# Graph transformer layer: neighbour gathers, linear attention, gated expert feed-forward network

A Trainium2 kernel in raw Bass, and a series of changes to it. Each change is traced through the code, then its result is given.

The kernel processes 12500 nodes as 25 tiles (`NG`) of 500 rows, each held as four groups of 125 partitions. Phase 1 normalises and transposes every tile, accumulates the key sums, and stores projected rows to the DRAM tables `table_xt` and `table_al`; `enter_phase2` makes an engine wait for `p1_pe`, `p1_act`, `p1_dve`, `p1_pool` and `tables`. Phase 2 is a software pipeline in which step i starts tile i (`a`), continues tile i - 1 (`b`) and finishes tile i - 2 (`c`). SP loads x and index tiles into two parity buffers, Pool gathers table rows by index, and PE, ACT and DVE do the matrix, activation and elementwise work. Each engine runs its own program, and counting semaphores order the engines against one another; `dma16` gives the count that the DMAs of one parity reach.

## The inputs

The reference program's inputs, by name, type and shape:

~~~text
x: float32 [12500, 256]
src: int32 [200000]
dst: int32 [200000]
L0_gnn_weight: float32 [256, 256]
L0_gnn_attn_l: float32 [4, 64]
L0_gnn_attn_r: float32 [4, 64]
L0_mix_Wq: float32 [256, 256]
L0_mix_Wk: float32 [256, 256]
L0_mix_Wv: float32 [256, 256]
L0_mix_Wm: float32 [256, 256]
L0_mix_W1: float32 [512, 512]
L0_mix_W2: float32 [512, 256]
L0_mix_g1: float32 [256]
L0_mix_b1: float32 [256]
L0_mix_g2: float32 [256]
L0_mix_b2: float32 [256]
L0_ffn_sW1: float32 [256, 256]
L0_ffn_sb1: float32 [256]
L0_ffn_sW2: float32 [256, 128]
L0_ffn_sb2: float32 [128]
L0_ffn_sW3: float32 [128, 256]
L0_ffn_sb3: float32 [256]
L0_ffn_eW1: float32 [4, 256, 128]
L0_ffn_eb1: float32 [4, 128]
L0_ffn_eW2: float32 [4, 128, 64]
L0_ffn_eb2: float32 [4, 64]
L0_ffn_eW3: float32 [4, 64, 256]
L0_ffn_eb3: float32 [4, 256]
L0_ffn_gW: float32 [256, 4]
L0_ffn_gb: float32 [4]
~~~

## The kernel

This version passes the check below. Parts that the changes do not touch are left out, as marked.

~~~python
from contextlib import ExitStack
import concourse.bass as bass
from concourse import mybir
F32 = mybir.dt.float32
F32R = mybir.dt.float32r
I32 = mybir.dt.int32
ALU = mybir.AluOpType
ACT = mybir.ActivationFunctionType
AXX = mybir.AxisListType.X
N_NODES = 12500
C = 256
HEADS, HEAD_CH = 4, 64
MIX_HEADS, MIX_CH = 8, 32
EXPERTS, TOPK = 4, 2
LN_EPS, ATT_EPS = 1e-5, 1e-6
P = 128
R = 125
T = 4
GR = R * T
NG = N_NODES // GR
CK = C // P
BANK = 512
XT_W = C + HEADS
XA_W = XT_W + HEADS
KX_W = C + 2
W_AT, W_TOTAL = {}, 0
for _name, _chunks, _cols in (("Wq", 2, 256), ("W1", 4, 512), ("W2", 4, 256), ("sW1", 2, 256), ("sW2", 2, 128),
                              ("sW3", 1, 256), ("eW1", 8, 128), ("eW2", 4, 128), ("eW3", 2, 256)):
    W_AT[_name] = (W_TOTAL, _cols)
    W_TOTAL += _chunks * _cols
SEMAPHORES = (
    "base", "den", "den_rows", "dx", "e1_lo", "e1_mm", "e1_relu", "e2_hi", "e2_lo", "e2_mm", "e2_relu", "e2g",
    "g_hi", "g_split", "gate_rows", "gates", "gath", "gb", "gnn", "gw", "h_lo", "h_mm", "h_relu", "hb_mm", "ident", "lg", "lg_mm", "lt_mm",
    "idx0", "idx1", "k_exp", "k_hi", "k_mm", "k_split", "kf", "kvT", "kv_mm", "kx", "kxT", "kxs", "kxt_mm", "mT",
    "mT_hi", "m_mm", "m_norm", "masks", "mt", "mv_m", "mv_x", "mv_x1", "mv_y", "mv_z", "out", "out_mm", "p1_act",
    "p1_dve", "p1_pe", "p1_pool", "q", "q_den", "q_exp", "q_mm", "qz", "qz_hi", "rs_m", "rs_x", "rs_x1", "rs_y",
    "rs_z", "s1_lo", "s1_mm", "s1_relu", "s2_lo", "s2_mm", "s2_relu", "scaleT", "scale_t", "soft_exp", "soft_sub",
    "st0", "st1", "t", "tab0", "tab1", "tables", "top_exp", "w2", "w2_mean", "w_first", "w_hi", "w_later", "w_lo",
    "w_split1", "x0", "x1", "x1T", "x1T_hi", "x1t", "xT", "xT_hi", "x_norm", "x_split", "xmid", "xn1", "xr_hi",
    "xr_ones", "xt2", "xt_mm", "xts", "y", "y0", "y1", "zT", "z_hi", "z_norm", "zeroed", "zt",
)
FIRST_LOADS, LATER_LOADS = 4, 29
def gps_layer(nc, A):
    ctx = ExitStack()
    with ctx:
        def sb(name, shape, dt=F32, stack=ctx):
            return stack.enter_context(nc.sbuf_tensor(name, shape, dt))
        S = {name: ctx.enter_context(nc.semaphore("s_" + name)) for name in SEMAPHORES}
        def due(count):
            return not isinstance(count, int) or count > 0
        table_xt = nc.dram_tensor("table_xt", [N_NODES, XT_W], F32)
        table_al = nc.dram_tensor("table_al", [N_NODES, HEADS], F32)
        xt_rows = table_xt.ap().rearrange("(g p j) n -> g p j n", p=R, j=T)
        al_rows = table_al.ap().rearrange("(g p j) n -> g p j n", p=R, j=T)
# ... lines 55 to 87 left out
        LX, LM, LY, LZ = (0, 4), 1, 2, 3
# ... lines 89 to 158 left out
        psum = ctx.enter_context(nc.psum_tensor("psum", [P, 8, BANK], F32))
        def colT(b, n=None):
            return psum[:, b, 0:GR] if n is None else psum[:, b:b + n, 0:GR]
        def rowt(b, j):
            return psum[0:R, b + j // 2, (j % 2) * C:(j % 2 + 1) * C]
        def rows4(b):
            return psum[0:R, b:b + 2, :].rearrange("p b (j n) -> p (b j) n", j=2)
        def wslice(t, name, chunk, lo=0, n=None):
            at, cols = W_AT[name]
            at += chunk * cols + lo
            return t[:, at:at + (cols if n is None else n)]
        def split_mm(pe, out, w, x, first, last):
            (wh, wl), (xh, xl) = w, x
            pe.matmul(out, wh, xh, start=first, stop=False)
            pe.matmul(out, wh, xl, start=False, stop=False)
            return pe.matmul(out, wl, xh, start=False, stop=last)
        block = ctx.enter_context(nc.Block())
        def steps(eng, step, first, last):
            turns = (last - first) // 2
            with eng.Fori(first, first + 2 * turns, 2) as i:
                step(i, first % 2)
                step(i + 1, (first + 1) % 2)
            for i in range(first + 2 * turns, last):
                step(i, i % 2)
        def dma16(v, par):
            return 16 * (v // 2 + 1) if isinstance(v, int) else 8 * (v - par) + 16
        def load_idx(sp, v, par):
            sp.dma_start(idx[par][:, 0, :], src_rows[v]).then_inc(S[f"idx{par}"], 16)
            sp.dma_start(idx[par][:, 1, :], dst_rows[v]).then_inc(S[f"idx{par}"], 16)
        def wr(name, chunks):
            at, cols = W_AT[name]
            return w_raw[:, at:at + chunks * cols].rearrange("p (c n) -> p c n", c=chunks)
        def rows_of(name):
            return A[name].rearrange("(c p) n -> p c n", p=P)
        def column(name):
            return A[name].rearrange("(c p) -> p c", p=P)
# ... lines 195 to 199 left out
        def enter_phase2(eng):
            eng.wait_ge(S["p1_pe"], 1)
            eng.wait_ge(S["p1_act"], 1)
            eng.wait_ge(S["p1_dve"], 1)
            eng.wait_ge(S["p1_pool"], 1)
            eng.wait_ge(S["tables"], 1)
        @block.sync
        def _(sp):
            def load_x(v, par, prefix):
                sp.dma_start(xb[par][:], x_rows[v]).then_inc(S[f"{prefix}{par}"], 16)
# ... lines 210 to 220 left out
            def load(to, of):
                sp.dma_start(to, of, allow_slow_non_contiguous=True).then_inc(S["w_later"], 16)
# ... lines 223 to 246 left out
            def phase1(v, par):
                if not isinstance(v, int) or v + 3 < NG:
                    sp.wait_ge(S["xn1"], T * (v + 2))
                    load_x(v + 3, 1 - par, "x")
                elif v + 2 <= NG:
                    sp.wait_ge(S["xn1"], T * (v + 2))
                    load_x((v + 3) % 2, (v + 3) % 2, "y")
                    load_idx(sp, (v + 3) % 2, (v + 3) % 2)
                sp.wait_ge(S["xts"], 2 * (v + 1))
                sp.dma_start(xt_rows[v], xts[par][:, :, 0:XT_W]).then_inc(S[f"tab{par}"], 16)
                sp.dma_start(al_rows[v], xts[par][:, :, XT_W:XA_W]).then_inc(S[f"tab{par}"], 16)
            steps(sp, phase1, 0, NG - 5)
            for v in range(NG - 5, NG):
                phase1(v, v % 2)
            sp.wait_ge(S["tab0"], 32 * ((NG + 1) // 2))
            sp.wait_ge(S["tab1"], 32 * (NG // 2))
            sp.nop().then_inc(S["tables"], 1)
            enter_phase2(sp)
            sp.dma_start(gb_bc[:], A["L0_ffn_gb"].partition_broadcast(R)).then_inc(S["gw"], 16)
            def phase2(i, par, a=True, c=True, more=True):
                if a and more:
                    sp.wait_ge(S["gath"], 128 * (i + 1))
                    load_idx(sp, i + 2, par)
                if c:
                    if due(i - 1):
                        sp.wait_ge(S["out"], i - 1)
                    sp.dma_start(out_rows[i - 2], xmid[par][:]).then_inc(S[f"st{par}"], 16)
                if a and more:
                    sp.wait_ge(S["t"], i + 1)
                    load_x(i + 2, par, "y")
            phase2(0, 0, c=False)
            phase2(1, 1, c=False)
            steps(sp, phase2, 2, NG - 2)
            for i in range(NG - 2, NG + 2):
                phase2(i, i % 2, a=i < NG, more=False)
            sp.wait_ge(S["st0"], 16 * ((NG + 1) // 2))
            sp.wait_ge(S["st1"], 16 * (NG // 2))
        @block.tensor
        def _(pe):
            def transposes(src, b, done, norm=None, before=0):
                for j in range(T):
                    if norm is not None:
                        pe.wait_ge(S[norm], before + j + 1)
                    for c in range(CK):
                        last = pe.transpose(psum[:, b + c, j * R:(j + 1) * R], src[:, j, c * P:(c + 1) * P],
                                            ident[0:R, 0:R])
                last.then_inc(S[done], 1)
            def tile(t, c, j):
                return t[:, c, j * R:(j + 1) * R]
            def p1_transpose(v, par):
                if due(v):
                    pe.wait_ge(S["x1T"], v)
                transposes(xn1[par], 0, "x1t", "xn1", T * v)
            def p1_k(v, par):
                pe.wait_ge(S["x1T"], v + 1)
                if due(v):
                    pe.wait_ge(S["kf"], v)
                for j in range(T):
                    for c in range(CK):
                        last = split_mm(pe, rowt(2, j), (tile(x1T_hi[par], c, j), tile(x1T_lo[par], c, j)),
                                        (wk_hi[:, c, :], wk_lo[:, c, :]), c == 0, c == CK - 1)
                last.then_inc(S["k_mm"], 1)
            def p1_table(v, par, pair):
                if due(2 * v + pair):
                    pe.wait_ge(S["xts"], 2 * v + pair)
                for j in (2 * pair, 2 * pair + 1):
                    for c in range(CK):
                        last = split_mm(pe, psum[0:R, 4 + j % 2, 0:XA_W],
                                        (tile(x1T_hi[par], c, j), tile(x1T_lo[par], c, j)),
                                        (wx_hi[:, c, :], wx_lo[:, c, :]), c == 0, c == CK - 1)
                last.then_inc(S["xt_mm"], 1)
            def p1_kx(v, par, pair, first=False, last=False):
# ... lines 319 to 327 left out
                if pair == 1:
                    end.then_inc(S["kx"], 1)
            def phase1(v, par, kx=True, more=True):
                p1_k(v, par)
                if more:
                    p1_transpose(v + 1, 1 - par)
                for pair in range(2):
                    p1_table(v, par, pair)
                    if kx:
                        p1_kx(v - 1, 1 - par, pair, first=isinstance(v, int) and v == 1)
            def hidden(name, chunk, o, b, x, n=CK):
                for c in range(n):
                    last = split_mm(pe, colT(b), (wslice(w_hi, name, chunk + c, o * P, P),
                                                  wslice(w_lo, name, chunk + c, o * P, P)),
                                    (x[0][:, c, :], x[1][:, c, :]), c == 0, c == n - 1)
                return last
            def p2_transpose_x(i):
                transposes(row_n, 2, "xt2", "x_norm", T * i)
            def p2_q(i):
                pe.wait_ge(S["xT"], i + 1)
                for q in range(CK):
                    last = hidden("Wq", 0, q, 6 + q, (xT_hi, xT_lo))
                last.then_inc(S["q_mm"], 1)
            def p2_den(i):
                pe.wait_ge(S["q"], i + 1)
                for j in range(T):
                    for q in range(CK):
                        last = pe.matmul(psum[0:R, 6, j * MIX_HEADS:(j + 1) * MIX_HEADS], tile(qf, q, j),
                                         ksum_h[:, q, :], start=q == 0, stop=q == CK - 1)
                last.then_inc(S["den"], 1)
            pe.wait_ge(S["ident"], 1)
            p1_transpose(0, 0)
            pe.wait_ge(S["w_split1"], 1)
# ... lines 361 to 365 left out
            for o in range(4):
                for c in range(CK):
                    last = pe.matmul(psum[:, 0, o:o + 1], wslice(w_raw, "W1", 2 + c, o * P, P), b1_col[:, c:c + 1],
                                     start=c == 0, stop=c == CK - 1)
            last.then_inc(S["hb_mm"], 1)
            for pair in range(2):
                p1_kx(NG - 1, (NG - 1) % 2, pair, last=True)
# ... lines 373 to 391 left out
            def w1_part(half, o, b, x):
                for c in range(CK):
                    k = 2 * half + c
                    last = split_mm(pe, colT(b), (wslice(w_hi, "W1", k, o * P, P), wslice(w_lo, "W1", k, o * P, P)),
                                    (x[0][:, c, :], x[1][:, c, :]), k == 0, k == 3)
                return last
# ... lines 398 to 411 left out
            def phase2(i, par, a=True, b=True, c=True, started=False):
# ... lines 413 to 425 left out
                def logits_of_z():
                    for c in range(CK):
                        pe.matmul(colT(1), gate_w[:, c, 0, :], z_hi[:, c, :], start=c == 0, stop=False)
                        last = pe.matmul(colT(1), gate_w[:, c, 1, :], z_lo[:, c, :], start=False, stop=c == CK - 1)
                    return last
                def hidden_of_xn():
                    w1_part(0, 0, 4, xT)
                    w1_part(0, 1, 5, xT)
# ... lines 434 to 505 left out
                if c:
# ... lines 507 to 519 left out
                    for q in range(2):
                        last = pe.matmul(colT(4 + q), gate_sel[:, q, :], scaleT[:], start=True, stop=True)
                    last.then_inc(S["gb"], 1)
                if a:
                    if not c:
                        if b:
                            if due(4 * (i - 1) + 2):
                                pe.wait_ge(S["h_relu"], 4 * (i - 1) + 2)
                        hidden_of_xn()
                    pe.wait_ge(S["qz"], i + 1)
                    for j in range(T):
                        for q in range(CK):
# ... lines 532 to 556 left out
            p2_den(0)
            pe.wait_ge(S["g_split"], 1)
            phase2(0, 0, b=False, c=False, started=True)
            phase2(1, 1, c=False)
# ... lines 561 to 565 left out
        def _(act):
            def normalize(out, src, which, done):
                for j in range(T):
                    act.activation(out[:, j, :], src(j), ACT.Identity, bias=nm[which][:, j:j + 1],
                                   scale=rs[which][:, j:j + 1]).then_inc(S[done], 1)
            def p1_norm(v, par):
                act.wait_ge(S["rs_x1"], v + 1)
                if due(v - 1):
                    act.wait_ge(S["x1t"], v - 1)
                if due(v - 1):
                    act.wait_ge(S["x_split"], v - 1)
                normalize(xn1[par], lambda j: xb[par][:, j, :], LX[par], "xn1")
            def p1_copyT(v, par):
                act.wait_ge(S["x1t"], v + 1)
                if due(2 * (v - 1)):
                    act.wait_ge(S["xt_mm"], 2 * (v - 1))
                act.activation(x1T_hi[par][:], colT(0, 2), ACT.Copy).then_inc(S["x1T_hi"], 1)
            def phase1(v, par, more=2):
                act.wait_ge(S["k_mm"], v + 1)
                if due(v):
                    act.wait_ge(S["k_split"], v)
                act.activation(kf[:], rows4(2), ACT.Exp).then_inc(S["k_exp"], 1)
                if more >= 1:
                    p1_copyT(v + 1, 1 - par)
                for pair in range(2):
                    act.wait_ge(S["xt_mm"], 2 * v + pair + 1)
                    if pair == 0:
                        if due(2 * dma16(v - 2, par)):
                            act.wait_ge(S[f"tab{par}"], 2 * dma16(v - 2, par))
                    act.activation(xts[par][:, 2 * pair:2 * pair + 2, :], psum[0:R, 4:6, 0:XA_W],
                                   ACT.Copy).then_inc(S["xts"], 1)
                if more >= 2:
                    p1_norm(v + 2, par)
# ... lines 599 to 607 left out
                if v == NG - 2:
                    act.wait_ge(S["w2_mean"], 1)
                    for k in range(4):
                        act.activation(wslice(w_hi, "W2", k), wslice(w_raw, "W2", k), ACT.Identity,
                                       bias=w2_nmean[:, k:k + 1])
                if v == NG - 1:
                    for c in range(CK):
                        act.activation(wslice(w_hi, "W1", 2 + c), wslice(w_raw, "W1", 2 + c), ACT.Identity,
                                       scale=g1_col[:, c:c + 1])
                lo, hi = plain_parts[v - (NG - 3)]
                act.activation(w_hi[:, lo:hi], w_raw[:, lo:hi], ACT.Copy).then_inc(S["w_hi"], 1)
            def p2_norm_x(i, par):
                act.wait_ge(S["rs_x"], i + 1)
                normalize(row_n, lambda j: xb[par][:, j, :], LX[par], "x_norm")
            def p2_copy_xT(i):
                act.wait_ge(S["xt2"], i + 1)
                act.activation(xT_hi[:], colT(2, 2), ACT.Copy).then_inc(S["xT_hi"], 1)
            def p2_exp(i):
                act.wait_ge(S["q_mm"], i + 1)
                if due(i):
                    act.wait_ge(S["qz"], i)
                act.activation(qf[:], colT(6, 2), ACT.Exp).then_inc(S["q_exp"], 1)
            p2_norm_x(0, 0)
            p2_copy_xT(0)
            act.wait_ge(S["kxt_mm"], 1)
            act.activation(kxT[:], psum[:, 4:6, 0:C], ACT.Copy).then_inc(S["kxT"], 1)
            p2_exp(0)
            act.wait_ge(S["p1_pe"], 1)
            act.activation(g_hi[:], psum[:, 5, :].rearrange("p (q n) -> p q n", q=CK),
                           ACT.Copy).then_inc(S["g_hi"], 1)
            act.drain().then_inc(S["p1_act"], 1)
            def relu_split(out, hi, b, bias, count, mm, done):
                if due(count):
                    act.wait_ge(S[mm], count)
                act.activation(out, colT(b), ACT.Relu, bias=bias)
                act.activation(hi, colT(b), ACT.Relu, bias=bias).then_inc(S[done], 1)
            def copy_scales(i):
                act.wait_ge(S["scale_t"], i + 1)
                act.activation(scaleT[:], colT(7), ACT.Copy).then_inc(S["scaleT"], 1)
            def soft_exp(i, a, c):
                act.wait_ge(S["soft_sub"], i + 1)
                part = soft[:, 0 if c else 1:2 if a else 1, :, :]
                act.activation(part, part, ACT.Exp).then_inc(S["soft_exp"], 1)
            def phase2(i, par, a=True, b=True, c=True, started=False):
                if b:
                    if due(i):
                        act.wait_ge(S["mt"], i)
                    act.activation(mT_hi[:], colT(0, 2), ACT.Copy).then_inc(S["mT_hi"], 1)
                if a and not started:
                    if b:
# ... lines 658 to 669 left out
                for o in range(2):
# ... lines 671 to 673 left out
                    if c and o == 0:
                        if due(i - 1):
                            act.wait_ge(S["zt"], i - 1)
                        act.activation(z_hi[:], colT(0, 2), ACT.Copy).then_inc(S["z_hi"], 1)
                if b:
                    if due(2 * (i - 2)):
# ... lines 680 to 687 left out
                if c:
                    if due(i - 2):
                        act.wait_ge(S["s2_lo"], i - 2)
                    for o in range(2):
                        relu_split(relu[2][:, o, :], s1_hi[:, o, :], 5 if o == 0 else 0, s1_bias[:, o:o + 1],
                                   2 * (i - 2) + o + 1, "s1_mm", "s1_relu")
                        if o == 0:
                            act.wait_ge(S["lg_mm"], i - 1)
                            act.activation(logitsT[:], colT(1), ACT.Copy).then_inc(S["lg"], 1)
                if a and not started:
                    p2_exp(i)
                if c:
                    for e in range(EXPERTS):
                        if e == 0:
                            if b:
                                act.wait_ge(S["h_lo"], 2 * (i - 1) + 1)
                            else:
                                act.wait_ge(S["e2_lo"], i - 2)
                        if e == 2:
                            if b:
                                act.wait_ge(S["h_lo"], 2 * (i - 1) + 2)
                            else:
                                act.wait_ge(S["e1_lo"], 2 * (i - 2))
# ... lines 711 to 714 left out
                    if due(i - 1):
                        act.wait_ge(S["gates"], i - 1)
                    act.activation(top_e[:], soft[:, 0, :, :], ACT.Exp).then_inc(S["top_exp"], 1)
                if a:
                    copy_scales(i)
# ... lines 720 to 723 left out
                if a:
                    for q in range(CK):
                        act.wait_ge(S["q_den"], 2 * i + q + 1)
                        act.activation(z_hi[:, q, :], qf[:, q, :], ACT.Copy).then_inc(S["qz_hi"], 1)
                if c:
                    if due(2 * (i - 2) + 1):
# ... lines 730 to 755 left out
        def _(dve):
            tt, ts, stt = dve.tensor_tensor, dve.tensor_scalar, dve.scalar_tensor_tensor
            def stats(which, tiles, src):
                for j in tiles:
                    dve.bn_stats(bn[which % 4][:, j, :], src(j))
            def aggregate(which, done):
                dve.drain()
                for j in range(T):
                    last = dve.bn_aggr(mv[which][:, j, :], bn[which % 4][:, j, :])
                last.then_inc(S[done], 1)
            def p1_stats(v, par):
                dve.drain()
                if due(dma16(v, par)):
                    dve.wait_ge(S[f"x{par}"], dma16(v, par))
                if due(v - 1):
                    dve.wait_ge(S["rs_x1"], v - 1)
                stats(LX[par], range(T), lambda j: xb[par][:, j, :])
                aggregate(LX[par], "mv_x1")
# ... lines 774 to 788 left out
            def p1_lowT(v, par):
                dve.wait_ge(S["x1T_hi"], v + 1)
                tt(x1T_lo[par][:], colT(0, 2), x1T_hi[par][:], ALU.subtract).then_inc(S["x1T"], 1)
            def phase1(v, par, more=2):
                if more >= 2:
                    p1_stats(v + 2, par)
                if due(v - 1):
                    dve.wait_ge(S["kx"], v - 1)
                dve.wait_ge(S["xn1"], T * (v + 1))
                if isinstance(v, int) and v < 2:
                    dve.wait_ge(S["xr_ones"], 1)
                dve.tensor_copy(xr_hi[par][:, :, 0:C], xn1[par][:]).then_inc(S["xr_hi"], 1)
                dve.wait_ge(S["k_exp"], v + 1)
                ts(kf[:], kf[:], 1.0, None, ALU.min)
                if more >= 1:
                    p1_lowT(v + 1, 1 - par)
                dve.drain()
                stt(kf[:], rows4(2), 1.0, kf[:], ALU.add, ALU.max).then_inc(S["kf"], 1)
                dve.drain()
                dve.tensor_copy(k_hi[par][:], kf[:]).then_inc(S["k_hi"], 1)
# ... lines 809 to 814 left out
            def small_constants():
# ... lines 816 to 840 left out
                dve.drain()
                ts(w2_nmean[:], w2_nmean[:], -1.0 / C, None, ALU.mult).then_inc(S["w2_mean"], 1)
                tt(out_bias[64:64 + EXPERTS + 1, :], ob_raw[64:64 + EXPERTS + 1, :], ob_hi[64:64 + EXPERTS + 1, :],
                   ALU.subtract)
            def second_parts(n):
                dve.wait_ge(S["w_hi"], n + 1)
                lo, hi = plain_parts[n]
                tt(w_lo[:, lo:hi], w_raw[:, lo:hi], w_hi[:, lo:hi], ALU.subtract).then_inc(S["w_lo"], 1)
                if n == 1:
                    for k in range(4):
                        stt(wslice(w_lo, "W2", k), wslice(w_raw, "W2", k), w2_nmean[:, k:k + 1],
                            wslice(w_hi, "W2", k), ALU.add, ALU.subtract)
            def x_stats(v, par):
                if due(dma16(v, par)):
                    dve.wait_ge(S[f"y{par}"], dma16(v, par))
                if due(v - 1):
                    dve.wait_ge(S["rs_x"], v - 1)
                stats(LX[par], range(T), lambda j: xb[par][:, j, :])
                aggregate(LX[par], "mv_x")
            def p2_lowT(i):
                dve.wait_ge(S["xT_hi"], i + 1)
                tt(xT_lo[:], colT(2, 2), xT_hi[:], ALU.subtract).then_inc(S["xT"], 1)
            def p2_feature(i):
                dve.wait_ge(S["q_exp"], i + 1)
                ts(qf[:], qf[:], 1.0, None, ALU.min)
                dve.drain()
                stt(qf[:], colT(6, 2), 1.0, qf[:], ALU.add, ALU.max).then_inc(S["q"], 1)
            for v in range(NG - 3, NG):
                if v == NG - 1:
                    dve.wait_ge(S["rs_x1"], NG)
                    x_stats(0, 0)
                phase1(v, v % 2, more=NG - 1 - v)
                if v == NG - 3:
                    small_constants()
                else:
                    second_parts(v - (NG - 3) - 1)
            second_parts(2)
            dve.wait_ge(S["kx"], NG)
            dve.tensor_copy(kx[:], psum[:, 6:8, 0:KX_W]).then_inc(S["kxs"], 1)
            for c in range(CK):
                stt(wslice(w_lo, "W1", 2 + c), wslice(w_raw, "W1", 2 + c), g1_col[:, c:c + 1],
                    wslice(w_hi, "W1", 2 + c), ALU.mult, ALU.subtract)
            p2_lowT(0)
            dve.wait_ge(S["hb_mm"], 1)
            dve.tensor_copy(h_bias[:], psum[:, 0, 0:4])
            dve.drain()
            per = MIX_HEADS // CK
            for q in range(CK):
                ts(ksum_h[:, q, q * per:(q + 1) * per], head_mask[:, 0:P:MIX_CH], kx[:, q, C:C + 1], None, ALU.mult)
            dve.wait_ge(S["kv_mm"], 1)
            for q in range(CK):
                last = tt(kvT[:, q, :], psum[:, 1, q * P:(q + 1) * P], head_mask[:], ALU.mult)
            last.then_inc(S["kvT"], 1)
            p2_feature(0)
            dve.wait_ge(S["g_hi"], 1)
            tt(g_lo[:], psum[:, 5, :].rearrange("p (q n) -> p q n", q=CK), g_hi[:],
               ALU.subtract).then_inc(S["g_split"], 1)
            dve.drain().then_inc(S["p1_dve"], 1)
            def soft_chain_in(i, par, a, c):
                if a:
                    dve.wait_ge(S["gath"], 128 * (i + 1))
                    tt(soft[:, 1, :, :], ag[par][:], xg[par][:, :, C:C + HEADS], ALU.add)
                    dve.drain()
                if c:
                    dve.wait_ge(S["lt_mm"], i - 1)
                    rows = psum[0:R, 5, :].rearrange("p (j n) -> p j n", j=T)
                    tt(soft[:, 0, :, :], rows[:, :, EXPERTS:2 * EXPERTS],
                       gb_bc[:].unsqueeze(1).broadcast_to([R, T, EXPERTS]), ALU.add)
                    dve.drain()
                    tt(soft[:, 0, :, :], rows[:, :, 0:EXPERTS], soft[:, 0, :, :], ALU.add)
                if a:
                    stt(soft[:, 1, :, :], soft[:, 1, :, :], 0.01, soft[:, 1, :, :], ALU.mult, ALU.max)
                s, m = soft_views(a, c)
                dve.drain()
                dve.reduce_max(m, s, AXX)
                dve.drain()
                tt(s, s, m.unsqueeze(3).broadcast_to(s.shape), ALU.subtract).then_inc(S["soft_sub"], 1)
            def soft_views(a, c):
                lo, hi = (0 if c else 1), (2 if a else 1)
                return soft[:, lo:hi, :, :], soft_s[:, lo:hi, :]
            def soft_chain_out(i, a, c):
                s, m = soft_views(a, c)
                dve.wait_ge(S["soft_exp"], i + 1)
                dve.reduce_sum(m, s, AXX)
                dve.drain()
                dve.reciprocal(m, m)
                dve.drain()
                last = tt(s, s, m.unsqueeze(3).broadcast_to(s.shape), ALU.mult)
                if c:
                    last.then_inc(S["gates"], 1)
                dve.drain()
            def compare(i):
                g = soft[:, 0, :, :]
                for n, op in enumerate((ALU.is_ge, ALU.is_gt)):
                    tt(cmpb[:, :, :, n, :], g.unsqueeze(2).broadcast_to([R, T, EXPERTS, EXPERTS]),
                       g.unsqueeze(3).broadcast_to([R, T, EXPERTS, EXPERTS]), op)
                dve.drain()
                cm = cmpb[:].rearrange("p t e n j -> p t (e n j)")
                tt(cm, cm, beats[:].rearrange("p e n j -> p (e n j)").unsqueeze(1).broadcast_to(
                    [R, T, 2 * EXPERTS * EXPERTS]), ALU.mult)
                dve.drain()
                dve.reduce_sum(rank[:], cmpb[:].rearrange("p t e n j -> p t e (n j)"), AXX)
            def top_weights(i):
# ... lines 944 to 958 left out
                for at in (0, 64):
                    dve.tensor_copy(scale_rows[:, :, at:at + EXPERTS], top_hi[:])
                tt(scale_rows[:, :, 32:32 + EXPERTS], top_e[:], top_hi[:], ALU.subtract).then_inc(S["gate_rows"], 1)
            def one_over_den(i):
                dve.wait_ge(S["den"], i + 1)
                ts(rden[:], psum[0:R, 6, 0:T * MIX_HEADS].rearrange("p (j h) -> p j h", j=T), ATT_EPS, None, ALU.add)
                dve.drain()
                dve.reciprocal(rden[:], rden[:])
                dve.drain()
                dve.tensor_copy(rden_hi[:], rden[:])
                dve.drain()
                dve.tensor_copy(scale_rows[:, :, 8:8 + MIX_HEADS], rden_hi[:])
                tt(scale_rows[:, :, 40:40 + MIX_HEADS], rden[:], rden_hi[:], ALU.subtract).then_inc(S["den_rows"], 1)
            def y_stats_end(i):
                if due(2 * i):
                    dve.wait_ge(S["w2"], 2 * i)
                stats(LY, (2, 3), lambda j: rowt(0, j))
                aggregate(LY, "mv_y")
            def residual(v, par, tiles):
                for j in tiles:
                    last = stt(base[:, j, :], xb[par][:, j, :], rs1[par][:, j:j + 1], b2_bc[:], ALU.mult, ALU.add)
                if T - 1 in tiles:
                    last.then_inc(S["t"], 1)
            def graph_layer(v, par):
# ... lines 983 to 985 left out
                for h in range(HEADS):
# ... lines 987 to 993 left out
                    if h == HEADS - 1:
                        last.then_inc(S["gnn"], 1)
                    dve.drain()
            def phase2(i, par, a=True, b=True, c=True, more=True, started=False):
                if b:
                    residual(i - 1, 1 - par, (0,))
                    if due(i):
                        dve.wait_ge(S["mT_hi"], i)
                    tt(mT_lo[:], colT(0, 2), mT_hi[:], ALU.subtract).then_inc(S["mT"], 1)
                    graph_layer(i - 1, 1 - par)
                if c:
# ... lines 1005 to 1047 left out
                if a:
                    if due(i):
                        dve.wait_ge(S["rs_m"], i)
                    for pair in range(2):
                        dve.wait_ge(S["m_mm"], 2 * i + pair + 1)
# ... lines 1053 to 1060 left out
                if b:
                    if due(i):
                        dve.wait_ge(S["rs_y"], i)
                    if due(dma16(i - 3, 1 - par)):
                        dve.wait_ge(S[f"st{1 - par}"], dma16(i - 3, 1 - par))
                    for j in range(T):
                        last = stt(xmid[1 - par][:, j, :], rowt(0, j), rs[LY][:, j:j + 1], g2_bc[:],
# ... lines 1068 to 1070 left out
                    if due(i):
                        dve.wait_ge(S["base"], i)
                    tt(xmid[1 - par][:], xmid[1 - par][:], base[:], ALU.add).then_inc(S["xmid"], 1)
                    dve.drain()
                    if due(i - 1):
# ... lines 1076 to 1082 left out
                if c:
                    if due(i - 1):
                        dve.wait_ge(S["out_mm"], i - 1)
                    tt(xmid[par][:], xmid[par][:], rows4(2), ALU.add).then_inc(S["out"], 1)
            enter_phase2(dve)
            dve.wait_ge(S["masks"], 1)
            phase2(0, 0, b=False, c=False, started=True)
            phase2(1, 1, c=False)
            dve.wait_ge(S["gw"], 16)
            phase2(2, 0)
            steps(dve, phase2, 3, NG - 1)
# ... lines 1094 to 1097 left out
        def _(pool):
            ptt, pts = pool.tensor_tensor, pool.tensor_scalar
            def rstd(which, mvs, count, done, plus_one=None):
                if due(count):
                    pool.wait_ge(S[mvs], count)
                ptt(veps[which][:], mv[which][:, :, 1], eps[:], ALU.add)
                pts(nmean[which][:], mv[which][:, :, 0], -1.0, None, ALU.mult)
                pool.drain()
                ptt(rs[which][:], veps[which][:], neg_half[:], ALU.pow)
                pool.drain()
                if plus_one is not None:
                    pts(plus_one[:], rs[which][:], 1.0, None, ALU.add)
                ptt(nm[which][:], nmean[which][:], rs[which][:], ALU.mult).then_inc(S[done], 1)
# ... lines 1111 to 1114 left out
            pool.affine_select(out=ident[:], in_=ident[:], compare_op=ALU.not_equal, fill=1.0, base=0,
                               pattern=[[-1, P]], channel_multiplier=1).then_inc(S["ident"], 1)
            rstd(LX[0], "mv_x1", 1, "rs_x1")
            pool.memset(ew2_raw, 0.0)
# ... lines 1119 to 1125 left out
            def p1_rstd(v, par):
                if due(T * (v - 1)):
                    pool.wait_ge(S["xn1"], T * (v - 1))
                rstd(LX[par], "mv_x1", v + 1, "rs_x1")
            def phase1(v, par, more=True):
                if more:
                    p1_rstd(v + 2, par)
                pool.wait_ge(S["xr_hi"], v + 1)
                if due(v - 1):
                    pool.wait_ge(S["kx"], v - 1)
                ptt(xr_lo[par][:, :, 0:C], xn1[par][:], xr_hi[par][:, :, 0:C], ALU.subtract).then_inc(S["x_split"], 1)
                pool.wait_ge(S["k_hi"], v + 1)
                ptt(k_lo[par][:], kf[:], k_hi[par][:], ALU.subtract).then_inc(S["k_split"], 1)
            p1_rstd(1, 1)
            phase1(0, 0)
            pool.memset(beats[:], 1.0)
            pool.memset(scale_rows[:], 0.0)
            pool.drain()
            for at in (0, 64):
                pool.memset(scale_rows[:, :, at + EXPERTS:at + EXPERTS + 1], 1.0)
            for n, sign in ((0, 1), (1, -1)):
                last = pool.affine_select(out=beats[:, :, n, :], in_=beats[:, :, n, :], compare_op=ALU.is_gt, fill=0.0,
                                          base=0, pattern=[[sign, EXPERTS], [-sign, EXPERTS]], channel_multiplier=0)
            last.then_inc(S["masks"], 1)
            phase1(1, 1)
            steps(pool, phase1, 2, NG - 3)
            def rs_of_x(v, par):
                if due(2 * dma16(v, par)):
                    pool.wait_ge(S[f"idx{par}"], 2 * dma16(v, par))
                if due(v - 1):
                    pool.wait_ge(S["t"], v - 1)
                if due(v - 1):
                    pool.wait_ge(S["gnn"], v - 1)
                rstd(LX[par], "mv_x", v + 1, "rs_x", plus_one=rs1[par])
            for v in range(NG - 3, NG):
                if v == NG - 1:
                    pool.wait_ge(S["xn1"], T * NG)
                    rs_of_x(0, 0)
                phase1(v, v % 2, more=v + 2 < NG)
            pool.drain().then_inc(S["p1_pool"], 1)
            def gathers(par):
                for j in range(T):
                    pool.indirect_dma_start(xg[par][:, j, :], None, table_xt.ap(), bass.IndirectOffsetOnAxis(
                        idx[par][:, 1, j:j + 1], 0)).then_inc(S["gath"], 16)
                    pool.indirect_dma_start(ag[par][:, j, :], None, table_al.ap(), bass.IndirectOffsetOnAxis(
                        idx[par][:, 0, j:j + 1], 0)).then_inc(S["gath"], 16)
            def low(out, src, hi, done):
                ptt(out, src, hi, ALU.subtract).then_inc(S[done], 1)
            def phase2(i, par, a=True, b=True, c=True, more=True):
                if a:
                    gathers(par)
                if b:
                    for n in range(2):
                        if due(4 * (i - 1) + 2 * n + 2):
                            pool.wait_ge(S["h_relu"], 4 * (i - 1) + 2 * n + 2)
                        low(h_lo[:, 2 * n:2 * n + 2, :], relu[n][:], h_hi[:, 2 * n:2 * n + 2, :], "h_lo")
                if c:
                    if due(2 * (i - 1)):
                        pool.wait_ge(S["s1_relu"], 2 * (i - 1))
                    low(s1_lo[:], relu[2][:], s1_hi[:], "s1_lo")
                if b:
                    if due(i):
                        pool.wait_ge(S["t"], i)
                    if due(i):
                        pool.wait_ge(S["gnn"], i)
                    bv = base[:].rearrange("p j (h d) -> p j h d", h=HEADS)
                    ptt(bv, bv, gnn[:].unsqueeze(2).broadcast_to([R, T, HEADS, HEAD_CH]),
                        ALU.add).then_inc(S["base"], 1)
                if c:
                    for n in range(2):
                        if due(4 * (i - 2) + 2 * n + 2):
                            pool.wait_ge(S["e1_relu"], 4 * (i - 2) + 2 * n + 2)
                        low(e1_lo[:, 2 * n:2 * n + 2, :], relu[n][:], e1_hi[:, 2 * n:2 * n + 2, :], "e1_lo")
                if a and more:
                    rs_of_x(i + 1, 1 - par)
                if b:
                    if due(i - 1):
                        pool.wait_ge(S["y"], i - 1)
                    rstd(LY, "mv_y", i, "rs_y")
                if c:
                    if due(i - 1):
                        pool.wait_ge(S["s2_relu"], i - 1)
                    low(s2_lo[:], relu[2][:, 0, :], s2_hi[:], "s2_lo")
                if a:
                    if due(T * i):
                        pool.wait_ge(S["m_norm"], T * i)
                    rstd(LM, "mv_m", i + 1, "rs_m")
                if b:
                    if due(T * (i - 1)):
                        pool.wait_ge(S["z_norm"], T * (i - 1))
                    rstd(LZ, "mv_z", i, "rs_z")
            enter_phase2(pool)
            phase2(0, 0, b=False, c=False)
            phase2(1, 1, c=False)
            phase2(2, 0)
            steps(pool, phase2, 3, NG - 1)
            phase2(NG - 1, (NG - 1) % 2, more=False)
            phase2(NG, NG % 2, a=False)
            phase2(NG + 1, (NG + 1) % 2, a=False, b=False)
_INS = ["x", "src", "dst", "L0_gnn_weight", "L0_gnn_attn_l", "L0_gnn_attn_r", "L0_mix_Wq", "L0_mix_Wk", "L0_mix_Wv",
        "L0_mix_Wm", "L0_mix_W1", "L0_mix_W2", "L0_mix_g1", "L0_mix_b1", "L0_mix_g2", "L0_mix_b2", "L0_ffn_sW1",
        "L0_ffn_sb1", "L0_ffn_sW2", "L0_ffn_sb2", "L0_ffn_sW3", "L0_ffn_sb3", "L0_ffn_eW1", "L0_ffn_eb1",
        "L0_ffn_eW2", "L0_ffn_eb2", "L0_ffn_eW3", "L0_ffn_eb3", "L0_ffn_gW", "L0_ffn_gb"]
def kernel(**inputs):
    import numpy as np
    import concourse.bacc as bacc
    from concourse.bass_utils import run_bass_kernel_spmd
    nc = bacc.Bacc("TRN2", target_bir_lowering=False, num_devices=1)
    arrays, aps = {}, {}
    for name in _INS:
        a = np.ascontiguousarray(inputs[name])
        arrays[f"in_{name}"] = a
        aps[name] = nc.dram_tensor(f"in_{name}", a.shape, mybir.dt.from_np(a.dtype), kind="ExternalInput").ap()
    aps["out"] = nc.dram_tensor("out_0", (N_NODES, C), F32, kind="ExternalOutput").ap()
# ... lines 1240 to 1243 left out
~~~

## The check

Each version is built for the chip and then run in the instruction-level simulator with its race detector on. The run must end, and the outputs must be finite and agree with the reference within bounds. A version can fail by a data race (a PSUM bank conflict among them), a semaphore race, a deadlock, NaN or inf, wrong values, a read of memory that it has not written, or a refusal by the build. The simulator fills memory that was never written with NaN and refuses most reads of bytes that still belong to an earlier tile.

## Change 1, to the kernel above

~~~diff
--- before.py
+++ after.py
@@ -30,7 +30,7 @@
     W_TOTAL += _chunks * _cols
 SEMAPHORES = (
     "base", "den", "den_rows", "dx", "e1_lo", "e1_mm", "e1_relu", "e2_hi", "e2_lo", "e2_mm", "e2_relu", "e2g",
-    "g_hi", "g_split", "gate_rows", "gates", "gath", "gb", "gnn", "gw", "h_lo", "h_mm", "h_relu", "hb_mm", "ident", "lg", "lg_mm", "lt_mm",
+    "g_hi", "g_split", "gate_rows", "gates", "gath0", "gath1", "gb", "gnn", "gw", "h_lo", "h_mm", "h_relu", "hb_mm", "ident", "lg", "lg_mm", "lt_mm",
     "idx0", "idx1", "k_exp", "k_hi", "k_mm", "k_split", "kf", "kvT", "kv_mm", "kx", "kxT", "kxs", "kxt_mm", "mT",
     "mT_hi", "m_mm", "m_norm", "masks", "mt", "mv_m", "mv_x", "mv_x1", "mv_y", "mv_z", "out", "out_mm", "p1_act",
     "p1_dve", "p1_pe", "p1_pool", "q", "q_den", "q_exp", "q_mm", "qz", "qz_hi", "rs_m", "rs_x", "rs_x1", "rs_y",
@@ -265,7 +265,7 @@
             sp.dma_start(gb_bc[:], A["L0_ffn_gb"].partition_broadcast(R)).then_inc(S["gw"], 16)
             def phase2(i, par, a=True, c=True, more=True):
                 if a and more:
-                    sp.wait_ge(S["gath"], 128 * (i + 1))
+                    sp.wait_ge(S[f"gath{par}"], 8 * dma16(i, par))
                     load_idx(sp, i + 2, par)
                 if c:
                     if due(i - 1):
@@ -898,7 +898,7 @@
             dve.drain().then_inc(S["p1_dve"], 1)
             def soft_chain_in(i, par, a, c):
                 if a:
-                    dve.wait_ge(S["gath"], 128 * (i + 1))
+                    dve.wait_ge(S[f"gath{par}"], 8 * dma16(i, par))
                     tt(soft[:, 1, :, :], ag[par][:], xg[par][:, :, C:C + HEADS], ALU.add)
                     dve.drain()
                 if c:
@@ -1150,8 +1150,6 @@
             phase1(1, 1)
             steps(pool, phase1, 2, NG - 3)
             def rs_of_x(v, par):
-                if due(2 * dma16(v, par)):
-                    pool.wait_ge(S[f"idx{par}"], 2 * dma16(v, par))
                 if due(v - 1):
                     pool.wait_ge(S["t"], v - 1)
                 if due(v - 1):
@@ -1163,17 +1161,15 @@
                     rs_of_x(0, 0)
                 phase1(v, v % 2, more=v + 2 < NG)
             pool.drain().then_inc(S["p1_pool"], 1)
-            def gathers(par):
-                for j in range(T):
+            def gathers(v, par, tiles):
+                for j in tiles:
                     pool.indirect_dma_start(xg[par][:, j, :], None, table_xt.ap(), bass.IndirectOffsetOnAxis(
-                        idx[par][:, 1, j:j + 1], 0)).then_inc(S["gath"], 16)
+                        idx[par][:, 1, j:j + 1], 0)).then_inc(S[f"gath{par}"], 16)
                     pool.indirect_dma_start(ag[par][:, j, :], None, table_al.ap(), bass.IndirectOffsetOnAxis(
-                        idx[par][:, 0, j:j + 1], 0)).then_inc(S["gath"], 16)
+                        idx[par][:, 0, j:j + 1], 0)).then_inc(S[f"gath{par}"], 16)
             def low(out, src, hi, done):
                 ptt(out, src, hi, ALU.subtract).then_inc(S[done], 1)
             def phase2(i, par, a=True, b=True, c=True, more=True):
-                if a:
-                    gathers(par)
                 if b:
                     for n in range(2):
                         if due(4 * (i - 1) + 2 * n + 2):
@@ -1188,15 +1184,24 @@
                         pool.wait_ge(S["t"], i)
                     if due(i):
                         pool.wait_ge(S["gnn"], i)
+                    if a and more:
+                        pool.wait_ge(S[f"idx{1 - par}"], 2 * dma16(i + 1, 1 - par))
                     bv = base[:].rearrange("p j (h d) -> p j h d", h=HEADS)
                     ptt(bv, bv, gnn[:].unsqueeze(2).broadcast_to([R, T, HEADS, HEAD_CH]),
                         ALU.add).then_inc(S["base"], 1)
+                if a and more:
+                    if not b:
+                        pool.wait_ge(S[f"idx{1 - par}"], 2 * dma16(i + 1, 1 - par))
+                    gathers(i + 1, 1 - par, (0, 1))
                 if c:
                     for n in range(2):
                         if due(4 * (i - 2) + 2 * n + 2):
                             pool.wait_ge(S["e1_relu"], 4 * (i - 2) + 2 * n + 2)
                         low(e1_lo[:, 2 * n:2 * n + 2, :], relu[n][:], e1_hi[:, 2 * n:2 * n + 2, :], "e1_lo")
+                        if n == 0 and a and more:
+                            gathers(i + 1, 1 - par, (2,))
                 if a and more:
+                    gathers(i + 1, 1 - par, (3,) if c else (2, 3))
                     rs_of_x(i + 1, 1 - par)
                 if b:
                     if due(i - 1):
@@ -1215,6 +1220,8 @@
                         pool.wait_ge(S["z_norm"], T * (i - 1))
                     rstd(LZ, "mv_z", i, "rs_z")
             enter_phase2(pool)
+            pool.wait_ge(S["idx0"], 2 * dma16(0, 0))
+            gathers(0, 0, range(T))
             phase2(0, 0, b=False, c=False)
             phase2(1, 1, c=False)
             phase2(2, 0)
~~~

The change issues the gathers of tile i + 1 during Pool's phase2(i), in pieces, splits gath into gath0 and gath1, and moves the idx waits out of rs_of_x. Two things are to be checked: whether every gathers call follows a wait covering the idx loads it reads, and whether xg[1 - par] and ag[1 - par] have no pending reader when they are refilled.

`load_idx` issues two DMAs, so tile v brings its idx semaphore to 32*(v//2+1), which is `2 * dma16(v, par)`. `gathers(0, 0, range(T))` follows a wait for 32 on idx0. In `phase2(0, 0, b=False, c=False)` the wait under `if not b:` asks 32 on idx1. From step 1 on the wait stands in the `if b:` block, 64 for tile 2, and every piece comes later on Pool. SP loads tile i + 1 in its phase2(i - 1), needing the gathers of tile i - 1 (issued before Pool's phase2(i - 1)), `t` at i - 1 and `out` at i - 3. Pool already holds `t` and `gnn` at i, so no circle forms.

xg[1 - par] and ag[1 - par] last held tile i - 1. DVE runs `graph_layer(i - 1, 1 - par)` in its phase2(i), and its last head raises gnn to i. Pool waits for that count before the first piece. Tiles 0 and 1 have no earlier occupant, and `enter_phase2` separates them from phase 1. Each tile adds 8*16 = 128 to its own parity's gath semaphore, so the neighbouring tile cannot fill the count.

Verdict: it passes the check.

Result: the version passed the check.

## Change 2, on top of change 1

~~~diff
--- before.py
+++ after.py
@@ -1190,8 +1190,6 @@
                     ptt(bv, bv, gnn[:].unsqueeze(2).broadcast_to([R, T, HEADS, HEAD_CH]),
                         ALU.add).then_inc(S["base"], 1)
                 if a and more:
-                    if not b:
-                        pool.wait_ge(S[f"idx{1 - par}"], 2 * dma16(i + 1, 1 - par))
                     gathers(i + 1, 1 - par, (0, 1))
                 if c:
                     for n in range(2):
@@ -1220,7 +1218,6 @@
                         pool.wait_ge(S["z_norm"], T * (i - 1))
                     rstd(LZ, "mv_z", i, "rs_z")
             enter_phase2(pool)
-            pool.wait_ge(S["idx0"], 2 * dma16(0, 0))
             gathers(0, 0, range(T))
             phase2(0, 0, b=False, c=False)
             phase2(1, 1, c=False)
~~~

The change removes Pool's idx wait ahead of the gathers in phase2 calls without b, and the idx0 wait ahead of the first gathers call. Two things are to be checked: whether the loads into idx[0] are ordered before gathers(0, 0, range(T)) reads them, and whether the loads into idx[1] are ordered before the gathers issued by phase2(0, 0) read them.

SP's phase1(23) computes `(v + 3) % 2` as 0 and issues the two loads into idx[0] ahead of that step's table stores. SP later waits for tab0 at 32*13 = 416 and tab1 at 32*12 = 384, the full count of every store, and only then executes `sp.nop().then_inc(S["tables"], 1)`. `enter_phase2(pool)` waits for `tables` before the first gather. `xt_rows[v]` has 125 as its slowest dimension, so a store runs on five engines, the largest divisor up to 16. The index loads cover the same 125 rows, so they use no engine outside the lowest five. The Trainium skill's page "DMA: Bandwidth & Descriptors" states that a semaphore increment lands only after every earlier write from its engine, across queues. The full tab counts therefore mean that idx[0] has landed.

The loads into idx[1] are issued in phase1(22), where `(v + 3) % 2` is 1, ahead of the stores of tiles 22, 23 and 24. The same five engines and the same tab counts cover them before Pool reaches `phase2(0, 0, b=False, c=False)`. Later refills of either buffer are awaited in the `if b:` block.

Verdict: it passes the check.

Result: the version passed the check.

## Change 3, on top of change 1

~~~diff
--- before.py
+++ after.py
@@ -1150,6 +1150,8 @@
             phase1(1, 1)
             steps(pool, phase1, 2, NG - 3)
             def rs_of_x(v, par):
+                if due(2 * dma16(v, par)):
+                    pool.wait_ge(S[f"idx{par}"], 2 * dma16(v, par))
                 if due(v - 1):
                     pool.wait_ge(S["t"], v - 1)
                 if due(v - 1):
~~~

The change puts the wait on idx{par} back at the head of rs_of_x, while the waits ahead of the gathers stay. Two things are to be checked: whether the count awaited for tile v is one that SP's load_idx calls reach by then, and whether SP can issue those loads without depending on Pool work that comes after rs_of_x.

`load_idx` adds 2*16 = 32 per tile, and tile v is number v//2+1 of its parity, so the loads bring `idx{par}` to 32*(v//2+1). The awaited `2 * dma16(v, par)` is that number, and its loop form 16*(v - par)+32 gives the same, 96 for tile 4 on idx0. In phase2 the call is `rs_of_x(i + 1, 1 - par)`. Ahead of it, either in the `if b:` block or under `if not b:`, Pool has already waited for the identical count on the identical semaphore, so the added wait is met when it is reached.

That leaves `rs_of_x(0, 0)`, which asks 32 on idx0 before `p1_pool`. SP issues these loads in phase1(23), behind `xn1` at T*25 = 100 and, from phase1(22), `xts` at 46. Pool has itself waited for `xn1` at T*NG = 100. ACT normalises tile 24 after both `xts` increments of its phase1(22), so 46 is there too. Neither count comes from Pool work behind this call, and the loads go out. Nothing raises idx0 further until SP's phase 2, which needs `p1_pool`.

Verdict: it passes the check.

Result: the version passed the check.

## Change 4, to the kernel above

~~~diff
--- before.py
+++ after.py
@@ -1150,8 +1150,6 @@
             phase1(1, 1)
             steps(pool, phase1, 2, NG - 3)
             def rs_of_x(v, par):
-                if due(2 * dma16(v, par)):
-                    pool.wait_ge(S[f"idx{par}"], 2 * dma16(v, par))
                 if due(v - 1):
                     pool.wait_ge(S["t"], v - 1)
                 if due(v - 1):
@@ -1163,8 +1161,10 @@
                     rs_of_x(0, 0)
                 phase1(v, v % 2, more=v + 2 < NG)
             pool.drain().then_inc(S["p1_pool"], 1)
-            def gathers(par):
-                for j in range(T):
+            def gathers(v, par, tiles):
+                if 0 in tiles:
+                    pool.wait_ge(S[f"idx{par}"], 2 * dma16(v, par))
+                for j in tiles:
                     pool.indirect_dma_start(xg[par][:, j, :], None, table_xt.ap(), bass.IndirectOffsetOnAxis(
                         idx[par][:, 1, j:j + 1], 0)).then_inc(S["gath"], 16)
                     pool.indirect_dma_start(ag[par][:, j, :], None, table_al.ap(), bass.IndirectOffsetOnAxis(
@@ -1172,8 +1172,6 @@
             def low(out, src, hi, done):
                 ptt(out, src, hi, ALU.subtract).then_inc(S[done], 1)
             def phase2(i, par, a=True, b=True, c=True, more=True):
-                if a:
-                    gathers(par)
                 if b:
                     for n in range(2):
                         if due(4 * (i - 1) + 2 * n + 2):
@@ -1191,12 +1189,17 @@
                     bv = base[:].rearrange("p j (h d) -> p j h d", h=HEADS)
                     ptt(bv, bv, gnn[:].unsqueeze(2).broadcast_to([R, T, HEADS, HEAD_CH]),
                         ALU.add).then_inc(S["base"], 1)
+                if a and more:
+                    gathers(i + 1, 1 - par, (0, 1))
                 if c:
                     for n in range(2):
                         if due(4 * (i - 2) + 2 * n + 2):
                             pool.wait_ge(S["e1_relu"], 4 * (i - 2) + 2 * n + 2)
                         low(e1_lo[:, 2 * n:2 * n + 2, :], relu[n][:], e1_hi[:, 2 * n:2 * n + 2, :], "e1_lo")
+                        if n == 0 and a and more:
+                            gathers(i + 1, 1 - par, (2,))
                 if a and more:
+                    gathers(i + 1, 1 - par, (3,) if c else (2, 3))
                     rs_of_x(i + 1, 1 - par)
                 if b:
                     if due(i - 1):
@@ -1215,6 +1218,7 @@
                         pool.wait_ge(S["z_norm"], T * (i - 1))
                     rstd(LZ, "mv_z", i, "rs_z")
             enter_phase2(pool)
+            gathers(0, 0, range(T))
             phase2(0, 0, b=False, c=False)
             phase2(1, 1, c=False)
             phase2(2, 0)
~~~

The change issues the gathers of tile i + 1 in pieces during Pool's phase2(i), moves the idx wait into gathers, and keeps the single semaphore gath. Two things are to be checked: whether each idx wait covers all pieces that read that idx buffer, and whether gath reaching 128 * (i + 1) implies that all gathers of tile i have landed.

`gathers` waits for `2 * dma16(v, par)` when `0 in tiles`. The pieces of a tile are (0, 1), then (2,) and (3,), or (2, 3), in that order on Pool, and `gathers(0, 0, range(T))` contains 0. Two loads of 16 per tile make that count exact, so the first piece's wait covers the index reads of all the pieces.

`gathers(0, 0, range(T))` issues eight DMAs of 16 each on gath, which add up to 128. `phase2(0, 0, b=False, c=False)` then waits only for idx1 at 32, loaded in SP's phase 1, and issues eight more for tile 1, up to 256. Nothing on Pool waits for gath in between, so sixteen DMAs share one semaphore in flight.

SP's phase2(0) waits for `128 * (i + 1)` = 128. The Trainium skill's page "DMA: Bandwidth & Descriptors" says that each engine posts its +1 when its own share lands, and that DMAs in flight on one semaphore fill each other's count. Seven gathers of tile 0 (112) and one of tile 1 (16) also make 128. The wait can pass with a tile 0 gather still open, and `load_idx(sp, i + 2, par)` then overwrites idx[0]: a semaphore race.

Verdict: it fails with a semaphore race.

Result: the version failed with a semaphore race.

~~~text
SemaphoreRace: SP (I-184) waits for semaphore $116 s_gath >= 128, which can be met by Pool (I-4700) (incremented it to 16), Pool (I-4703) (incremented it to 32), Pool (I-4706) (incremented it to 48), Pool (I-4709) (incremented it to 64), Pool (I-4712) (incremented it to 80), Pool (I-4715) (incremented it to 96), Pool (I-4718) (incremented it to 112), Pool (I-4721) (incremented it to 128) and also by Pool (I-4725) (incremented it to 144), Pool (I-4728) (incremented it to 160), Pool (I-4731) (incremented it to 176), Pool (I-4734) (incremented it to 192), Pool (I-4737) (incremented it to 208), Pool (I-4740) (incremented it to 224), Pool (I-4743) (incremented it to 240), Pool (I-4746) (incremented it to 256): on hardware the wait may pass after either.
~~~

## Change 5, to the kernel above

~~~diff
--- before.py
+++ after.py
@@ -1188,6 +1188,8 @@
                         pool.wait_ge(S["t"], i)
                     if due(i):
                         pool.wait_ge(S["gnn"], i)
+                    if a and more:
+                        pool.wait_ge(S[f"idx{1 - par}"], 2 * dma16(i + 1, 1 - par))
                     bv = base[:].rearrange("p j (h d) -> p j h d", h=HEADS)
                     ptt(bv, bv, gnn[:].unsqueeze(2).broadcast_to([R, T, HEADS, HEAD_CH]),
                         ALU.add).then_inc(S["base"], 1)
~~~

The change makes Pool wait in phase2, before the base addition, for the index loads of tile i + 1 on the other parity's idx semaphore. Two things are to be checked: whether SP can issue and complete those loads while Pool is held before signalling base, and whether 2 * dma16(i + 1, 1 - par) equals the count those loads produce, inside and outside the Fori loop.

SP issues the loads of tile i + 1 in its phase2(i - 1), behind `sp.wait_ge(S["gath"], 128 * (i + 1))`, there 128*i. Pool issued the gathers of tile i - 1 at the head of its own phase2(i - 1), so that count arrives without more Pool work. SP's step before it needs `t` at i - 1 and `out` at i - 3. Pool has just waited for `t` at i. It has also waited for `gnn` at i, raised by `graph_layer(i - 1, 1 - par)` in DVE's phase2(i), which lies behind the `out` increments of all earlier steps. SP never waits for `base`, so the loads complete while Pool is held.

Each tile adds two DMAs of 16 to its parity's semaphore. Outside the loop, step 1 asks 2*16*2 = 64 for tiles 0 and 2, and step 23 asks 2*16*13 = 416 for the thirteen even tiles. Inside `Fori` the form is 16*(i + 1 - (1 - par))+32: step 3 gives 96 for tiles 0, 2 and 4, and step 4 gives 96 for tiles 1, 3 and 5. The step with `more=False` skips the wait, and SP's last load is tile 24.

Verdict: it passes the check.

Result: the version passed the check.
